# A change to a kernel

A Trainium2 kernel in raw Bass. Each change is traced through the code before it is run; then its result is given, and at the end why.

## The inputs

From the reference program:

~~~python
kernel_name = 'mk_perceiver_d2_seqx_r8_890e76'
~~~

The reference program's inputs, by name, type and shape:

~~~text
x: float32 [32, 64, 256]
ctx_512: float32 [32, 1601, 64]
L0_xattn_Wq: float32 [2048, 256]
L0_xattn_w_kc_q: float32 [16, 128, 192]
L0_xattn_w_kc_kv: float32 [16, 128, 64]
L0_xattn_W_qr: float32 [16, 192, 64]
L0_xattn_W_kr: float32 [16, 64, 64]
L0_xattn_Wo: float32 [256, 2048]
L0_attn_w_qkv: float32 [768, 256]
L0_attn_b_qkv: float32 [768]
L0_attn_w_out: float32 [256, 256]
L0_attn_b_out: float32 [256]
L0_ffn_Wr: float32 [16, 256]
L0_ffn_br: float32 [16]
L0_ffn_W1: float32 [1024, 256]
L0_ffn_W2: float32 [256, 1024]
L1_xattn_Wq: float32 [256, 256]
L1_xattn_Wkv_expand: float32 [512, 64]
L1_xattn_Wout: float32 [256, 256]
L1_attn_Wq: float32 [256, 2048]
L1_attn_bq: float32 [2048]
L1_attn_Wk: float32 [256, 128]
L1_attn_bk: float32 [128]
L1_attn_Wv: float32 [256, 128]
L1_attn_bv: float32 [128]
L1_attn_Wo: float32 [2048, 256]
L1_attn_bo: float32 [256]
L1_ffn_Wr: float32 [256, 8]
L1_ffn_We: float32 [8, 256, 256]
L1_ffn_be: float32 [8, 256]
~~~

## The kernel

This version passes the check below. Parts that the changes do not touch are left out, as marked.

~~~python
from contextlib import ExitStack
import concourse.bass as bass
from concourse import mybir
ALU = mybir.AluOpType
ACT = mybir.ActivationFunctionType
AX = mybir.AxisListType
F32 = mybir.dt.float32
F16 = mybir.dt.float16
I32 = mybir.dt.int32
P = 128
B, S, D = 32, 64, 256
L, DC = 1601, 64
H = 16
TOK = B * S
NT = TOK // P
KT = -(-L // P)
FULL_T = KT - 1
TAIL = L - FULL_T * P
QC = H * S
HH = H // 2
UNITS = 2 * KT
# ... lines 22 to 35 stand in the diff
LAST_VALUES = ((12,), (12,))
HOLD_U = (5, 7)
SUMS_U = (7, 14)
MAX_U = ((6, 9, 11, 15, 17, 19, 21, 24), (5, 8, 10, 13, 15, 19, 21, 23))
INVERT_STEP = (2, 5)
NORM_STEP = (3, 7)
PRODUCT_STEP = (6, 8)
QUERY_STEP = (4, 5)
OUT_STEP = 7
ROPE_K, KEY_LOW_K = (5, 4), (12, 7)
KEY_HIGH_U = (21, 15)
QUERY_U = (15, 18)
OUT_U = 21
SHIFT_U = 24
def rows(t):
    return P if t < FULL_T else TAIL
FIRST_U = 12
SHARED = 1024 * (RING + 2) + 512
class Steps:
    def __init__(self, engine, sem, base=0):
        self.engine, self.sem, self.base, self.n = engine, sem, base, 0
# ... lines 57 to 81 left out
        last = dve.tensor_scalar(out_tiles[t], x_tiles[t], mv[:, t, 0:1], root[:, t:t + 1], ALU.subtract, ALU.mult)
    return last
class First:
    def __init__(self, nc, ctx):
        def sb(name, shape):
            return ctx.enter_context(nc.sbuf_tensor(name, shape, F32))
        def sem(name):
            return ctx.enter_context(nc.semaphore(name))
# ... lines 90 to 103 left out
        self.cols_ready = sem("cols2_ready")
        self.cols_copied = sem("cols2_copied")
        self.att0_in = sem("att0_in")
def part_one(nc, a, x_res, ident, own, own_in, first):
    with ExitStack() as ctx:
        def sb(name, shape, dt=F32):
            return ctx.enter_context(nc.sbuf_tensor(name, shape, dt))
        def sem(name):
            return ctx.enter_context(nc.semaphore(name))
        to_query = sb("to_query", [P, 2, HH, 2, DC])
        to_out = sb("to_out", [P, HH, D])
        y_cols = sb("y_cols", [P, 2, TOK])
        turns = sb("turns", [P, KT, 2, DC])
        raw = [sb(f"raw{j}", [P, KT, DC]) for j in range(2)]
        k_one = [sb(f"k_one{j}", [P, L], F16) for j in range(2)]
        ident16 = sb("ident16", [P, P], F16)
        consts_in = sem("consts_in")
        keys_in = [sem(f"keys_in{j}") for j in range(2)]
        CONSTS = 6
        def load(sp, b, j):
            src = a["ctx"][bass.ds(b, 1), :, :].rearrange("a l d -> (a l) d")
            sp.dma_start(raw[j][:, 0:FULL_T, :], src[0:FULL_T * P, :].rearrange("(p t) d -> p t d", t=FULL_T)).then_inc(keys_in[j], 16)
            sp.dma_start(raw[j][0:TAIL, FULL_T, :], src[FULL_T * P:L, :]).then_inc(keys_in[j], 16)
        products = sb("products", [P, KT, 2, DC])
        kv_next = [sb(f"kv_next{j}", [P, KT, DC]) for j in range(2)]
# ... lines 129 to 134 stand in the diff
        q_max = [sb(f"q_max{j}", [P, HH, S], F16) for j in range(2)]
        q_hi = sb("q_hi", [P, 2, HH, S], F16)
        q_lo = sb("q_lo", [P, 2, HH, S], F16)
        maxes = sb("maxes", [P, QT, 2])
        neg_max = sb("neg_max", [P, QT], F16)
        shift_row = sb("shift_row", [QT, P], F16)
# ... lines 141 to 144 left out
        ones = sb("ones", [P, DC])
        mixed = sb("mixed", [P, HH, 2, S])
# ... lines 147 to 149 left out
        wqr = [rows_of[0:DC, first_of:first_of + HG * 192].rearrange("p (h d) -> p h d", h=HG)
               for rows_of, first_of in ((shared, 2 * H * D), (kv_both[:, :, :, :].rearrange("p j t d -> p (j t d)"), 0))]
        wkr = first.att_w[:, :, :, :].rearrange("p a b q -> p (a b q)")[0:DC, :].rearrange("p (h d) -> p h d", h=H)
        wkv = mixed[:, :, :, :].rearrange("p h j s -> p (h j) s")
        wo = own["wo1"]
# ... lines 155 to 162 stand in the diff
        w_bank = ctx.enter_context(nc.psum_tensor("w_bank", [P, 512], F32))
        ones_made = sem("ones_made")
        products_made = sem("products_made")
        rope_done = sem("rope_done")
# ... lines 167 to 175 stand in the diff
        query_low = sem("query_low")
        query_placed = sem("query_placed")
        max_ready = sem("max_ready")
        max_taken = sem("max_taken")
# ... lines 180 to 183 left out
        score_ready = sem("score_ready")
        exp_done = sem("exp_done")
        value_done = sem("value_done")
# ... lines 187 to 195 left out
        x_in = [sem(f"x_in{g}") for g in range(NG)]
# ... lines 197 to 204 left out
        cols_ready = sem("cols_ready")
        cols_copied = sem("cols_copied")
# ... lines 207 to 216 left out
        dests += [to_out[:, 2 * g:2 * g + 2, :] for g in range(HH // 2)]
        block = ctx.enter_context(nc.Block())
        def exists(b):
            return not isinstance(b, int) or b < B
        def walk(engine, step):
            step(0)
            with engine.Fori(1, NT - 2) as i:
                step(i)
            step(NT - 2)
            step(NT - 1)
        @block.sync
        def _(sp):
            def place_queries(n, j):
                sp.wait_ge(query_low, 2 * ((n - j) // 2) + 2 if isinstance(n, int) else n - j + 2)
                for e in range(2):
                    own_half = slice(DC * e, DC * e + DC)
                    for to in range(2):
                        sp.dma_start(q_both[j][DC * to:DC * to + DC, HH * e:HH * e + HH, :], q_hi[own_half, j, :, :]).then_inc(query_placed, 16)
                    sp.dma_start(q_shift[j][0:DC, HH * e:HH * e + HH, :], q_lo[own_half, j, :, :]).then_inc(query_placed, 16)
            def place_kv(n, j):
                sp.dma_start(kv[j][:, :, :], kv_next[j][:, :, :]).then_inc(kv_placed, 16)
# ... lines 238 to 247 stand in the diff
                             shift_row[:, :]).then_inc(shift_placed, 16)
            def load_next(n, j):
                sp.wait_ge(products_made, n - 1)
                load(sp, n, j)
            def step(i):
# ... lines 253 to 266 stand in the diff
                tiles = slice(GT * g, GT * g + GT)
                sp.dma_start(x_res[:, tiles, :], a["x"].rearrange("(t p) d -> p t d", p=P)[:, tiles, :]).then_inc(x_in[g], 16)
            def place_first_queries(piece):
                heads = slice(4 * piece, 4 * piece + 4)
                sp.wait_ge(query_high, piece + 1)
                sp.dma_start(q_max[0][:, heads, :], q_hi[:, 0, heads, :]).then_inc(q_first_placed, 16)
# ... lines 273 to 281 left out
            sp.dma_start(ident16[:, :], a["ident16"]).then_inc(consts_in, 16)
            for j in range(2):
                sp.dma_start(k_one[j][DC:DC + 1, :], a["key_ones"]).then_inc(consts_in, 16)
                sp.dma_start(raw[j][TAIL:P, FULL_T, :], a["raw_rest"]).then_inc(consts_in, 16)
            load(sp, 0, 0)
            sp.dma_start(wq, a["wq"]).then_inc(wq_in, 16)
            load_x(2)
            load(sp, 1, 1)
            load_x(3)
            sp.dma_start(wkv, a["wkv"]).then_inc(out_weights_in, 16)
# ... lines 292 to 302 stand in the diff
            load_next(3, 1)
            place_shift(0, 0)
            sp.wait_ge(job_ready, len(dests))
            load_own(sp, a, own, own_in)
            walk(sp, step)
            for dst, source in ((first.att_w[:, :, :, :], "att0_w"), (first.att_b[:, :], "att0_b"), (first.block_mask[:, :], "block_mask")):
                sp.dma_start(dst, a[source]).then_inc(first.att0_in, 16)
        @block.gpsimd
        def _(pool):
            def rope(n, j):
                halves = "p t (e d) -> p t e d"
                pool.wait_ge(products_made, n + 1)
                if not (isinstance(n, int) and n < 2):
                    pool.wait_ge(kv_placed, 16 * (n - 1))
                    pool.wait_ge(key_low, n - 1)
                pool.tensor_tensor(kv_next[j][:, :, :].rearrange(halves, e=2), products[:, :, 0, :].rearrange(halves, e=2),
                                   products[:, :, 1, :].rearrange(halves, e=2)[:, :, ::-1, :], ALU.add).then_inc(rope_done, 1)
            def key_lows(n, j):
                pool.wait_ge(key_high, n + 1)
                pool.tensor_tensor(k_split[:, :, 0, :], kv_next[j][:, :, :], k_split[:, :, 1, :], ALU.subtract).then_inc(key_low, 1)
            def step(i):
                for j in range(2):
                    b = 2 * i + j
                    for k in range(1, ADDS + 1):
                        if exists(b + 2) and k == ROPE_K[j]:
                            rope(b + 2, j)
                        if exists(b + 2) and k == KEY_LOW_K[j]:
                            key_lows(b + 2, j)
                        if not exists(b + 1):
                            continue
                        pool.wait_ge(exp_done, UNITS * b + 2 * k + 2)
                        if k == 1:
                            if not (isinstance(b, int) and b < 2):
# ... lines 336 to 346 left out
        def _(act):
            def query_copy(tile, piece):
                act.wait_ge(query_ready, 2 * tile + piece + 1)
                if piece == 0 and not (isinstance(tile, int) and tile == 0):
                    act.wait_ge(query_placed, QUERY_DMAS * 2 * tile)
                    act.wait_ge(q_max_placed[1], 16 * tile)
                    if isinstance(tile, int) and tile == 1:
                        act.wait_ge(q_first_placed, 32)
                    else:
                        act.wait_ge(q_max_placed[0], 16 * (tile - 1))
                act.activation(q_hi[:, :, 4 * piece:4 * piece + 4, :].rearrange("p b a s -> p a b s"),
                               w_bank[:, :].rearrange("p (a b s) -> p a b s", a=4, b=2), ACT.Copy).then_inc(query_high, 1)
# ... lines 359 to 370 stand in the diff
            def hold(b):
                act.wait_ge(value_done, KT * (b + 1))
                if not (isinstance(b, int) and b == 0):
                    act.wait_ge(norm_done, b)
                act.activation(held[:, :], v_bank[:, :], ACT.Copy).then_inc(held_done, 1)
            def first_cols():
                for c in range(2):
                    act.wait_ge(first.cols_ready, c + 1)
                    act.activation(first.y_t[:, c, :], m_bank[0][:, GTOK * c:GTOK * c + GTOK], ACT.Copy).then_inc(first.cols_copied, 1)
            def step(i):
                for j in range(2):
                    b = 2 * i + j
                    behind = not (isinstance(b, int) and b == 0)
                    for u in range(UNITS):
                        k, half = divmod(u, 2)
                        act.wait_ge(score_ready, UNITS * b + u + 1)
                        if half == 0 and (behind or k >= RING):
                            last = k - RING
                            batch = b
                            if last < 0:
                                last = max(t for t in range(k, KT, RING))
                                batch = b - 1
                            act.wait_ge(value_done, KT * batch + last + 1)
                            if last <= ADDS:
                                act.wait_ge(sum_added, ADDS * batch + max(last, 1))
                            else:
                                act.wait_ge(sum_ready, batch + 1)
                        n_rows = rows(k)
# ... lines 399 to 406 stand in the diff
                            query_copy(i + 1, QUERY_U.index(u))
                        if exists(b + 1) and u == SHIFT_U:
                            shift_copy(b + 1)
                        if not exists(b + 1) and u == FIRST_U:
                            first_cols()
            def job(n):
                act.wait_ge(job_ready, n + 1)
                src = job_bank[n][0:dests[n].shape[0], :]
                act.activation(dests[n], src.rearrange("p (h d) -> p h d", d=dests[n].shape[-1]), ACT.Copy).then_inc(job_copied, 1)
            def cols(g):
                for c in range(2):
                    act.wait_ge(cols_ready, 2 * g + c + 1)
                    act.activation(y_cols[:, c, GTOK * g:GTOK * g + GTOK], s_bank[c][:, :], ACT.Copy).then_inc(cols_copied, 1)
            for n in range(4):
                job(n)
            cols(0)
# ... lines 423 to 442 stand in the diff
                act.wait_ge(joined, 2 * s + 1)
                act.activation(first.att_vo[s][:, :, :].rearrange("p k d -> p (k d)"), m_bank[1 - s][:, 0:2 * D], ACT.Copy).then_inc(joined_copied, 1)
        @block.vector
        def _(dve):
            def rope_products(n, j):
                dve.wait_ge(keys_in[j], 32 * ((n - j) // 2 + 1) if isinstance(n, int) else 16 * (n - j) + 32)
                if not (isinstance(n, int) and n == 0):
                    dve.wait_ge(rope_done, n)
                dve.tensor_tensor(products[:, :, :, :], raw[j][:, :, :].unsqueeze(2).broadcast_to([P, KT, 2, DC]), turns[:, :, :, :], ALU.mult).then_inc(products_made, 1)
            def query_lows(tile, piece):
                dve.wait_ge(query_high, 2 * tile + piece + 1)
                heads = slice(4 * piece, 4 * piece + 4)
                dve.tensor_tensor(q_lo[:, :, heads, :].rearrange("p b a s -> p a b s"), w_bank[:, :].rearrange("p (a b s) -> p a b s", a=4, b=2),
                                  q_hi[:, :, heads, :].rearrange("p b a s -> p a b s"), ALU.subtract).then_inc(query_low, 1)
            def take_max(n, s):
                pair, part = divmod(s, 2)
                first, end = KEY_HALVES[part]
                for r in range(2):
                    dve.wait_ge(max_ready, QT * 2 * n + 2 * s + r + 1)
                    g = pair + r * (QT // 2)
                    dve.tensor_reduce(maxes[:, g, part:part + 1], m_bank[r][:, 0:end - first], AX.X, ALU.max).then_inc(max_taken, 1)
# ... lines 464 to 466 left out
            def invert(b):
                dve.wait_ge(sum_ready, b + 1)
                dve.reciprocal(w_bank[:, :], w_bank[:, :]).then_inc(inverted, 1)
            def normalise(b, j):
                dve.wait_ge(inverted, b + 1)
                dve.wait_ge(held_done, b + 1)
                dve.tensor_tensor(mixed[:, :, j, :], held[:, :].rearrange("p (h s) -> p h s", h=HH),
                                  w_bank[:, :].rearrange("p (h s) -> p h s", h=HH), ALU.mult).then_inc(norm_done, 1)
            def add_out(tile):
                dve.wait_ge(out_ready, tile + 1)
                xt = x_res[:, bass.ds(tile, 1), :].rearrange("p a d -> p (a d)")
                dve.tensor_tensor(xt, w_bank[:, 0:D], xt, ALU.add).then_inc(x_added, 1)
            def sum_heads():
                wo1 = own["wo1"]
                dve.wait_ge(own_in, 16 * len(OWN))
# ... lines 482 to 484 left out
                dve.tensor_tensor(own["wo1_sum"][:, :], wo1[:, 0, :], wo1[:, 1, :], ALU.add).then_inc(heads_summed, 1)
            def last_batch(b, j):
                layernorm_rows(dve, Steps(dve, first.ln_steps), [x_res[:, t, :] for t in range(GT)], [first.y[:, t, :] for t in range(GT)],
                               first.stats, first.mv, first.half_var, first.root, first.work).then_inc(first.rows_ready, 1)
                for k in range(1, ADDS + 1):
                    dve.wait_ge(exp_done, UNITS * b + 2 * k + 2)
# ... lines 491 to 500 left out
            def step(i):
                for j in range(2):
                    b = 2 * i + j
                    behind = not (isinstance(b, int) and b == 0)
                    if not exists(b + 1):
                        last_batch(b, j)
                        continue
                    for s in range(STEPS_MAX + 1):
                        if exists(b + 1) and s == STEPS_MAX:
# ... lines 510 to 514 left out
                        if j == 0 and exists(b + 2) and s in QUERY_STEP:
                            query_lows(i + 1, QUERY_STEP.index(s))
                        if j == 0 and behind and s == OUT_STEP:
                            add_out(i - 1)
                        if exists(b + 3) and s == PRODUCT_STEP[j]:
                            rope_products(b + 3, 1 - j)
                        if not exists(b + 2) and s == PRODUCT_STEP[j]:
                            sum_heads()
                        if exists(b + 1) and s < STEPS_MAX:
# ... lines 524 to 531 stand in the diff
            normalise_rows(0)
            normalise_rows(1)
            dve.wait_ge(consts_in, 16 * CONSTS)
            rope_products(0, 0)
            normalise_rows(2)
            rope_products(1, 1)
            normalise_rows(3)
            for piece in range(2):
                query_lows(0, piece)
                for s in range(4 * piece, 4 * piece + 4):
# ... lines 542 to 547 left out
            for s, bo in enumerate((own["bo0"], own["bo1"])):
# ... lines 549 to 552 left out
        def _(pe):
            def queries(tile, piece):
                for pair in range(4):
                    for c in range(2):
                        h = 4 * piece + pair
# ... lines 558 to 573 stand in the diff
                if isinstance(n, int) and n == 0:
                    if s % 4 == 0:
# ... lines 576 to 583 stand in the diff
                    w = min(512, end - first - col)
                    keys = slice(first + col, first + col + w)
                    for r, k_rows in enumerate((k_one[j], k_both[j])):
                        of = slice(DC * r, DC * r + DC)
                        last = pe.matmul(m_bank[r][:, col:col + w], q_max[j][of, 2 * pair:2 * pair + 2, :].rearrange("p h s -> p (h s)"),
# ... lines 589 to 591 left out
            def shift_rows(n):
                pe.wait_ge(shift_known, n + 1)
                pe.matmul(w_bank[0:QT, 0:P], neg_max[:, :], ident16[:, :], start=True, stop=True).then_inc(shift_ready, 1)
            def score(b, j, u):
                t, half = divmod(u, 2)
                keys = slice(P * t, P * t + rows(t))
                heads = slice(HH * half, HH * half + HH)
                out = s_bank[u % 2][0:rows(t), :]
                if not (isinstance(b, int) and b == 0 and u < 2):
                    pe.wait_ge(exp_done, UNITS * b + u - 1)
                if u == 0:
                    pe.wait_ge(query_placed, QUERY_DMAS * (b + 1))
                pe.matmul(out, k_both[j][:, keys], q_both[j][:, heads, :].rearrange("p h s -> p (h s)"), start=True, stop=False)
                if u == 0:
                    pe.wait_ge(shift_placed, 16 * (b + 1))
                pe.matmul(out, k_one[j][0:DC + 1, keys], q_shift[j][0:DC + 1, heads, :].rearrange("p h s -> p (h s)"),
                          start=False, stop=True).then_inc(score_ready, 1)
            def values(b, j, t):
                pe.wait_ge(exp_done, UNITS * b + 2 * t + 2)
                if t == 0:
                    pe.wait_ge(kv_placed, 16 * (b + 1))
                    if not (isinstance(b, int) and b == 0):
                        pe.wait_ge(held_done, b)
                for half in range(2):
                    last = pe.matmul(v_bank[DC * half:DC * half + DC, :], kv[j][0:rows(t), t, :], probs[t % RING][0:rows(t), half, :],
                                     start=(t == 0), stop=(t == KT - 1))
                last.then_inc(value_done, 1)
            def add_keys(b, j):
                pe.wait_ge(sum_added, ADDS * (b + 1))
                pe.wait_ge(ones_made, 1)
                for half in range(2):
                    last = pe.matmul(w_bank[DC * half:DC * half + DC, :], ones[:, :], sums[j][:, half, :], start=True, stop=True)
                last.then_inc(sum_ready, 1)
            def project(tile):
                pe.wait_ge(norm_done, 2 * tile + 2)
                for h in range(HH):
                    last = pe.matmul(w_bank[:, 0:D], mixed[:, h, :, :].rearrange("p j s -> p (j s)"), to_out[:, h, :], start=(h == 0), stop=(h == HH - 1))
                last.then_inc(out_ready, 1)
            def step(i):
                for j in range(2):
                    b = 2 * i + j
                    n = b + 1
                    behind = not (isinstance(b, int) and b == 0)
                    for u in range(UNITS):
                        score(b, j, u)
                        if u == OUT_U and j == 0 and behind:
                            if exists(b + 2):
                                pe.wait_ge(query_low, 2 * i + 4)
                            project(i - 1)
                        if exists(n) and u in MAX_U[j]:
                            find_max(n, 1 - j, MAX_U[j].index(u))
                        if u == LAST_VALUES_U and behind:
                            for t in LAST_VALUES[1 - j]:
                                values(b - 1, 1 - j, t)
# ... lines 646 to 653 stand in the diff
                                pe.wait_ge(x_added, i)
                            elif j == 0:
                                pe.wait_ge(query_low, 2 * i + 4)
                            else:
                                pe.wait_ge(norm_done, b)
                            shift_rows(n)
                        if exists(b + 2) and j == 0 and u in QUERY_U:
                            piece = QUERY_U.index(u)
                            if piece == 1:
                                pe.wait_ge(query_low, 2 * i + 3)
# ... lines 664 to 671 stand in the diff
                pe.wait_ge(max_taken, QT * 2 * B)
                pe.wait_ge(first.rows_ready, 1)
                for c in range(2):
                    for t in range(GT):
                        last = pe.transpose(m_bank[0][:, GTOK * c + P * t:GTOK * c + P * t + P], first.y[:, t, P * c:P * c + P], ident[:, :])
                    last.then_inc(first.cols_ready, 1)
            def join_values():
                pe.wait_ge(own_in, 16 * len(OWN))
                for c in range(2):
                    for k in range(2):
                        last = pe.matmul(m_bank[1][:, D * c:D * c + D], own["wv0"][:, k, P * c:P * c + P], own["wo0"][:, k, :], start=(k == 0), stop=(k == 1))
                last.then_inc(joined, 1)
                for k in range(2):
                    last = pe.matmul(m_bank[1][:, 2 * D:3 * D], own["bv0"][:, k, :], own["wo0"][:, k, :], start=(k == 0), stop=(k == 1))
                last.then_inc(joined, 1)
                pe.wait_ge(heads_summed, 4)
                pe.wait_ge(first.cols_copied, 2)
                for c in range(2):
                    last = pe.matmul(m_bank[0][:, D * c:D * c + D], own["wv1"][:, P * c:P * c + P], own["wo1_sum"][:, :], start=True, stop=True)
                last.then_inc(joined, 1)
                pe.matmul(m_bank[0][:, 2 * D:3 * D], own["bv1"][:, :], own["wo1_sum"][:, :], start=True, stop=True).then_inc(joined, 1)
            def turn_rows(g):
                pe.wait_ge(rows_ready, g + 1)
                for c in range(2):
                    if g >= 1:
                        pe.wait_ge(cols_copied, 2 * (g - 1) + c + 1)
                    for t in range(GT):
                        last = pe.transpose(s_bank[c][:, P * t:P * t + P], y[g][:, t, P * c:P * c + P], ident[:, :])
                    last.then_inc(cols_ready, 1)
            def key_job(c, g):
                for h in range(HG):
                    last = pe.matmul(job_bank[2 * c + g][0:96, DC * h:DC * h + DC], wqr[g][:, h, 96 * c:96 * c + 96], wkr[:, HG * g + h, :], start=True, stop=True)
                last.then_inc(job_ready, 1)
            def joint_job(g):
                for h in range(HG):
                    for c in range(2):
                        last = pe.matmul(job_bank[4 + g][:, DC * h:DC * h + DC], wkc[:, c, HG * g + h, :], qr_kr[c][g][:, h, :], start=(c == 0), stop=(c == 1))
                last.then_inc(job_ready, 1)
            def query_job(p, c, pairs):
                for pair in pairs:
                    for g in range(2):
                        h = HG * g + 4 * p + pair
                        last = pe.matmul(job_bank[6 + 2 * p + c][:, DC * (2 * pair + g):DC * (2 * pair + g) + DC], wq[:, h, P * c:P * c + P], kc_kr[:, h, :], start=True, stop=True)
                if 3 in pairs:
                    last.then_inc(job_ready, 1)
            def out_job(g):
                if g > 0:
                    pe.wait_ge(job_copied, 10 + g)
                for h in range(2 * g, 2 * g + 2):
                    for half in range(2):
                        last = pe.matmul(v_bank[DC * half:DC * half + DC, D * (h - 2 * g):D * (h - 2 * g) + D],
                                         wkv[:, HH * half + h, :], wo[:, HH * half + h, :], start=True, stop=True)
# ... lines 724 to 728 left out
            pe.wait_ge(ident_in, 16)
            turn_rows(0)
            pe.wait_ge(wkc_in, 16)
            pe.wait_ge(job_copied, 4)
# ... lines 733 to 750 stand in the diff
            pe.wait_ge(query_low, 1)
            pe.wait_ge(job_copied, 10)
# ... lines 753 to 759 stand in the diff
            out_job(1)
            find_max(0, 0, 4)
            turn_rows(3)
            out_job(2)
# ... lines 764 to 769 left out
            pe.wait_ge(cols_copied, 2 * NG)
# ... lines 771 to 798 left out
def stage_after(part, r):
    return (part, 1) if r == 0 else ((part + 1) % PARTS, 0)
# ... lines 801 to 810 left out
def part_two(nc, a, out_dram, x_res, ident, own, first):
    with ExitStack() as ctx:
        def sb(name, shape, dt=F32):
            return ctx.enter_context(nc.sbuf_tensor(name, shape, dt))
        def sem(name):
            return ctx.enter_context(nc.semaphore(name))
# ... lines 817 to 834 left out
        bank = [ctx.enter_context(nc.psum_tensor(f"bank{k}", [P, 512], F32)) for k in range(8)]
# ... lines 836 to 856 left out
        cols_ready, cols_copied = first.cols_ready, first.cols_copied
# ... lines 858 to 870 left out
        keep_t = sb("keep_t", [NB0, GTOK], F16)
        hidden = own["wo1"][:, :, :].rearrange("p (c a) d -> p c (a d)", c=HC)
        ctx_first = sb("ctx_first", [P, 2 * GT, 2, S])
        xq = sb("xq", [P, 2, GTOK])
        kept = nc.dram_tensor("kept", (2, NB0, GTOK), F16, kind="Internal").ap()
        masks = [half.bitcast(F16).rearrange("p a (b t) -> p (a b) t", t=GTOK) for half in (lin[:, 2:4, :], xq[:, :, :])]
# ... lines 877 to 916 left out
        mask_placed = [sem(f"mask_placed{part}") for part in range(2)]
# ... lines 918 to 954 left out
        block = ctx.enter_context(nc.Block())
        SCALE = [float(D) ** -0.5, 1.0 / P]
        def x_tile(g, t):
            return x_res[:, bass.ds(g * GT + t, 1), :].rearrange("p a d -> p (a d)")
        def x_tiles(g, t, n):
            return x_res[:, bass.ds(g * GT + t, n), :].rearrange("p a d -> p (a d)")
        @block.sync
        def _(sp):
            def load(g):
                sp.dma_start(ctx_first[:, :, :, :], a["ctx_first"][:, bass.ds(g * 2 * GT, 2 * GT), :, :]).then_inc(first_in, 16)
            def place_keys(g):
                sp.wait_ge(wide_zeroed, 32)
                for c in range(2):
                    sp.wait_ge(xk_copied, 2 * g + c + 1)
                    for h in range(HPC):
                        sp.dma_start(wide_k[c][HD * h:HD * h + HD, :, h, :], xk[HD * h:HD * h + HD, c, :, :]).then_inc(wide_placed[c], 16)
            def place_masks(r, g):
# ... lines 972 to 974 left out
                for part in range(2):
                    for e in range(2):
                        half = slice(HF // NB0 * e, HF // NB0 * e + HF // NB0)
                        rows_of = kept[r, :, :].rearrange("(a c e) t -> a e c t", a=2, e=2)[part, e, :, :]
                        sp.dma_start(masks[part][half, :, :], rows_of.unsqueeze(0).broadcast_to([HF // NB0, HC // 2, GTOK])).then_inc(mask_placed[part], 16)
            def step(i, ahead):
                for r in range(2):
                    place_masks(r, 2 * i + r)
                for r in range(2):
                    place_keys(2 * i + r)
                    if ahead or r == 0:
                        sp.wait_ge(xv_ready, 4 * (2 * i + r) + 4)
                        load(2 * i + r + 1)
                for r in range(2):
                    g = 2 * i + r
                    sp.wait_ge(x_new, 2 * PARTS * i + 2 * PARTS - 1 + r)
                    sp.dma_start(out_dram[bass.ds(g * GTOK, GTOK), :].rearrange("(t p) d -> p t d", p=P), x_res[:, bass.ds(g * GT, GT), :]).then_inc(stored, 16)
            sp.dma_start(pair_v[:, :, :, :], a["pair_v"]).then_inc(pair_v_const, 16)
            load(0)
# ... lines 994 to 996 left out
            with sp.Fori(0, NG // 2 - 1) as i:
                step(i, True)
            step(NG // 2 - 1, False)
            sp.wait_ge(stored, 16 * NG)
        @block.gpsimd
        def _(pool):
            def step(i, is_last):
                def add_row(s, r):
                    pool.wait_ge(rows_ready, 2 * PARTS * i + 6 * s + r + 1)
                    pool.sem_inc(pool_passed, 1)
                    rows = x_res[:, bass.ds((2 * i + r) * GT, GT), :]
# ... lines 1008 to 1018 left out
            with pool.Fori(0, NG // 2 - 1) as i:
                step(i, False)
            step(NG // 2 - 1, True)
        @block.scalar
        def _(act):
            def copy_cols(n, part, r):
                for c in range(2):
                    act.wait_ge(cols_ready, 2 * n + c + 1)
                    act.activation(y_t[r][:, c, :], bank[COL_BANKS[part][r][c]][:, :], ACT.Copy).then_inc(cols_copied, 1)
            def step(i, is_last):
                def cols_of_next(part, r):
                    if not (is_last and part == PARTS - 1 and r == 1):
                        copy_cols(2 * PARTS * i + 2 * part + r + 1, *stage_after(part, r))
                def attention(s, r):
# ... lines 1033 to 1041 left out
                    act.activation(vals[:, 0:2, :].rearrange("p t d -> p (t d)"), bank[6][:, :], ACT.Copy).then_inc(vals_copied, 1)
# ... lines 1043 to 1047 left out
                    for h in range(2):
                        two = slice(2 * P * h, 2 * P * h + 2 * P)
                        act.wait_ge(att_turned, 2 * n + h + 1)
                        act.activation(att_pt[:, two], bank[1 - h][:, two], ACT.Copy).then_inc(att_turned_copied, 1)
                    cols_of_next(3 * s, r)
                def copy_keys(g, banks):
                    for c in range(2):
                        act.wait_ge(xk_ready, 2 * g + c + 1)
                        act.activation(xk[:, c, :, :].rearrange("p b s -> p (b s)"), bank[banks[c]][:, :], ACT.Copy).then_inc(xk_copied, 1)
                def feed_forward(r):
# ... lines 1058 to 1060 left out
                    for c in range(HC):
                        act.wait_ge(hidden_ready, HC * g + c + 1)
                        act.activation(hidden[:, c, :], bank[3 + c % 2][:, :], ACT.Gelu).then_inc(gelu_done, 1)
                        if c == 3:
                            act.wait_ge(keep_turned, g + 1)
                            act.activation(keep_t[:, :], bank[7][0:NB0, :], ACT.Copy).then_inc(keep_copied, 1)
                    cols_of_next(1, r)
                def cross_attention(r):
                    g = 2 * i + r
                    for c in range(2):
                        act.wait_ge(xq_ready, 2 * g + c + 1)
                        act.activation(xq[:, c, :], bank[c][:, :], ACT.Copy).then_inc(xq_copied, 1)
                    def place_values(k):
                        act.wait_ge(xv_ready, 4 * g + k + 1)
                        for e in range(2):
                            own_rows = slice(S * e, S * e + S)
                            last = act.activation(pair_v[own_rows, 2 * k:2 * k + 2, :, HD * e:HD * e + HD],
                                                  bank[XV_BANKS[k]][own_rows, :].rearrange("p (b a e d) -> p b a e d", b=2, a=HPC, e=2)[:, :, :, e, :], ACT.Copy)
# ... lines 1079 to 1082 left out
                    for n in range(SM + 2):
                        if n >= 2:
                            act.wait_ge(xpt_ready, SM * g + n - 1)
                            act.activation(xpt[n % 2][:, :, :].rearrange("p a q -> p (a q)"), bank[XPT_BANKS[n % 2]][:, :], ACT.Copy).then_inc(xpt_copied, 1)
# ... lines 1087 to 1094 left out
                    act.activation(xot[:, 0, :], bank[XOT_BANKS[0]][:, :], ACT.Copy).then_inc(xot_by_act, 1)
                    cols_of_next(2, r)
                def mix_experts(r):
# ... lines 1098 to 1101 left out
                    act.activation(gate_t[:, :], bank[7][0:NE, :], ACT.Copy).then_inc(gate_copied, 1)
# ... lines 1103 to 1115 left out
            with act.Fori(0, NG // 2 - 1) as i:
                step(i, False)
            step(NG // 2 - 1, True)
        @block.vector
        def _(dve):
            square = "p (t i j) -> p t i j"
            def step(i, is_last):
                def normalised(part, r):
                    n = 2 * PARTS * i + 2 * part + r
                    g = 2 * i + r + (2 if part == PARTS else 0)
                    if part > 0:
# ... lines 1127 to 1131 left out
                def normalise_other(part, r):
                    if r == 0:
                        normalised(part, 1)
                    elif part + 1 < PARTS or not is_last:
                        normalised(part + 1, 0)
# ... lines 1137 to 1259 left out
            with dve.Fori(0, NG // 2 - 1) as i:
                step(i, False)
            step(NG // 2 - 1, True)
        @block.tensor
        def _(pe):
            def tile(t):
                return slice(P * t, P * t + P)
            def turn_cols(n, part, r):
                pe.wait_ge(rows_ready, n + 1)
                for c in range(2):
                    for t in range(GT):
                        last = pe.transpose(bank[COL_BANKS[part][r][c]][:, tile(t)], y[r][:, t, P * c:P * c + P], ident[:, :])
                    last.then_inc(cols_ready, 1)
            def step(i, is_last):
# ... lines 1274 to 1276 left out
                def take_cols(part, r):
                    pe.wait_ge(cols_copied, 2 * (2 * PARTS * i + 2 * part + r) + 2)
                def banks_free(part, r):
                    if part + r > 0 or is_last:
                        pe.wait_ge(x_new, 2 * PARTS * i + 2 * part + r)
# ... lines 1282 to 1324 left out
                def keys_of_context(g, banks):
# ... lines 1326 to 1328 left out
                    for c in range(2):
                        pe.matmul(bank[banks[c]][:, :], x_wk[DC * c:DC * c + DC, P * c:P * c + P], ctx_first[DC * c:DC * c + DC, :, 0, :], start=True, stop=True).then_inc(xk_ready, 1)
# ... lines 1331 to 1490 left out
OWN = {"wv0": [P, 2, D],
# ... lines 1492 to 1495 left out
def load_own(sp, a, own, own_in):
    for name in OWN:
        sp.dma_start(own[name][tuple(slice(None) for _ in OWN[name])], a[name]).then_inc(own_in, 16)
def bass_perceiver_two_layers(nc, a, out):
    with ExitStack() as ctx:
        x_res = ctx.enter_context(nc.sbuf_tensor("x_res", [P, NT, D], F32))
        ident = ctx.enter_context(nc.sbuf_tensor("ident", [P, P], F32))
        own = {name: ctx.enter_context(nc.sbuf_tensor(name, shape, F32)) for name, shape in OWN.items()}
        own["wo1_sum"] = ctx.enter_context(nc.sbuf_tensor("wo1_sum", [P, D], F32))
        first = First(nc, ctx)
        own_in = ctx.enter_context(nc.semaphore("own_in"))
# ... lines 1507 to 1537 left out
    first = i["ctx_512"][:, :S, :].transpose(2, 0, 1)
# ... lines 1539 to 1571 left out
~~~

## The check

Each version is built for the chip and then run in the instruction-level simulator with its race detector on. The run must end, and the outputs must be finite and agree with the reference within bounds. A version can fail by a data race, a semaphore race, a deadlock, NaN or inf, wrong values, a read of memory that it has not written, or a refusal by the build. The simulator fills memory that was never written with NaN and refuses most reads of bytes that still belong to an earlier tile. The race detector takes semaphore waits and drains, with what follows from them, as order. Queue order serves between TensorE's matmuls and transposes, except in the row-tile case below; on another engine it does not order a compute instruction's write after an earlier compute instruction's read, whatever the distance. It also counts as data races, when nothing orders them, two engines on one PSUM bank and 32-partition quadrant, reads included; two matmuls from different row tiles of one tiling mode into one bank and quadrant; and two Pool instructions in which different Q7 cores both read or both write the same 16 partitions, the cores being counted from each operand's start partition. A wait on an engine's compute instruction covers its earlier compute instructions. Most reads of SBUF or PSUM bytes last written under another tensor's name are refused, padding included.

## Change 1, to the kernel above

~~~diff
--- before.py
+++ after.py
@@ -22,14 +22,12 @@
 QT = QC // P
 STEPS_MAX = QT
 KEY_HALVES = ((0, 801), (801, 1601))
-TURNS = ((0, 8), (8, KT))
 RING = 7
 ADDS = KT - 1
 GT = 4
 NG = NT // GT
 GTOK = GT * P
 EPS = 1e-5
-TURN_U = (0, 3)
 VALUES_U = ({10: (0, 1, 2, 3), 13: (4,), 23: (5,), 24: (6, 7, 8), 25: (9, 10, 11)},
             {9: (0,), 12: (1,), 17: (2, 3), 20: (4, 5), 22: (6,), 24: (7, 8), 25: (9, 10, 11)})
 LAST_VALUES_U = 1
@@ -129,6 +127,7 @@
         kv_both = sb("kv_both", [P, 2, KT, DC])
         kv = [kv_both[:, j, :, :] for j in range(2)]
         k_split = sb("k_split", [P, KT, 2, DC], F16)
+        k_turned = sb("k_turned", [P, KT, P], F16)
         k_both = [sb(f"k_both{j}", [P, L], F16) for j in range(2)]
         q_both = [sb(f"q_both{j}", [P, H, S], F16) for j in range(2)]
         q_shift = [sb(f"q_shift{j}", [P, H, S], F16) for j in range(2)]
@@ -155,8 +154,8 @@
         qr_kr = [[piece[0:96, :, :].rearrange("p k (a d) -> p (k a) d", d=DC) for piece in pair]
                  for pair in (first.att_vo, (own["wv0"], own["wo0"]))]
         kc_kr = first.y_t[:, :, :].rearrange("p c (a d) -> p (c a) d", d=DC)
-        y_rest = sb("y_rest", [P, 2, GT, D])
-        y = [first.y[:, :, :], y_rest[:, 0, :, :], y_rest[:, 1, :, :], first.y[:, :, :]]
+        y_rest = sb("y_rest", [P, GT, D])
+        y = [first.y[:, :, :], y_rest[:, :, :], first.y[:, :, :], y_rest[:, :, :]]
         m_bank = [ctx.enter_context(nc.psum_tensor(f"m_bank{k}", [P, 1024], F32)) for k in range(2)]
         s_bank = [ctx.enter_context(nc.psum_tensor(f"s_bank{k}", [P, 512], F32)) for k in range(2)]
         v_bank = ctx.enter_context(nc.psum_tensor("v_bank", [P, 512], F32))
@@ -167,9 +166,8 @@
         key_high = sem("key_high")
         key_low = sem("key_low")
         kv_placed = sem("kv_placed")
-        turned_ready = sem("turned_ready")
         keys_turned = sem("keys_turned")
-        k_one_placed = [sem(f"k_one_placed{piece}") for piece in range(2)]
+        keys_placed = sem("keys_placed")
         q_max_placed = [sem(f"q_max_placed{j}") for j in range(2)]
         query_ready = sem("query_ready")
         query_high = sem("query_high")
@@ -238,10 +236,18 @@
             def place_maximum_queries(n, j):
                 sp.wait_ge(query_high, 2 * ((n - j) // 2) + 2 if isinstance(n, int) else n - j + 2)
                 sp.dma_start(q_max[j][:, :, :], q_hi[:, j, :, :]).then_inc(q_max_placed[j], 16)
-            def place_key_highs(n, j, piece):
-                first, end = P * TURNS[piece][0], min(P * TURNS[piece][1], L)
-                sp.wait_ge(keys_turned, 2 * n + piece + 1)
-                sp.dma_start(k_one[j][0:DC, first:end], k_both[j][DC:P, first:end]).then_inc(k_one_placed[piece], 16)
+            def turn_keys(n):
+                sp.wait_ge(key_low, n + 1)
+                if not (isinstance(n, int) and n == 0):
+                    sp.wait_ge(keys_placed, 32 * n)
+                sp.dma_start(k_turned[:, :, :], k_split[:, :, :, :].rearrange("p t a d -> p (t a d)"), transpose=True).then_inc(keys_turned, 16)
+            def place_keys(n, j):
+                sp.wait_ge(keys_turned, 16 * (n + 1))
+                if not (isinstance(n, int) and n < 2):
+                    sp.wait_ge(score_ready, UNITS * (n - 1))
+                turned = k_turned[:, :, :].rearrange("p t k -> p (t k)")
+                sp.dma_start(k_one[j][0:DC, :], turned[DC:P, 0:L]).then_inc(keys_placed, 16)
+                sp.dma_start(k_both[j][:, :], turned[:, 0:L]).then_inc(keys_placed, 16)
             def place_shift(n, j):
                 sp.wait_ge(shift_copied, n + 1)
                 sp.dma_start(q_shift[j][DC:DC + 1, :, :].rearrange("p h s -> p (h s)"),
@@ -253,14 +259,15 @@
                 for j in range(2):
                     b = 2 * i + j
                     if exists(b + 1):
-                        for piece in range(2):
-                            place_key_highs(b + 1, 1 - j, piece)
+                        place_keys(b + 1, 1 - j)
                         place_kv(b + 1, 1 - j)
                         place_queries(b + 1, 1 - j)
                     if exists(b + 4):
                         load_next(b + 4, j)
                     if exists(b + 2):
                         place_maximum_queries(b + 2, j)
+                    if exists(b + 2):
+                        turn_keys(b + 2)
                     if exists(b + 1):
                         place_shift(b + 1, 1 - j)
             def load_x(g):
@@ -292,11 +299,12 @@
             sp.dma_start(wo[:, :, :], a["wo"]).then_inc(out_weights_in, 16)
             sp.wait_ge(rope_done, 1)
             sp.wait_ge(job_ready, 4)
+            turn_keys(0)
             place_kv(0, 0)
-            for piece in range(2):
-                place_key_highs(0, 0, piece)
+            place_keys(0, 0)
             for piece in range(2):
                 place_first_queries(piece)
+            turn_keys(1)
             place_maximum_queries(1, 1)
             place_queries(0, 0)
             load_next(2, 0)
@@ -359,12 +367,8 @@
             def key_highs(b, j):
                 act.wait_ge(rope_done, b + 1)
                 if not (isinstance(b, int) and b == 0):
-                    act.wait_ge(turned_ready, 2 * b)
+                    act.wait_ge(keys_turned, 16 * b)
                 act.activation(k_split[:, :, 1, :], kv_next[j][:, :, :], ACT.Copy).then_inc(key_high, 1)
-            def turned_copy(n, j, piece):
-                first, end = P * TURNS[piece][0], min(P * TURNS[piece][1], L)
-                act.wait_ge(turned_ready, 2 * n + piece + 1)
-                act.activation(k_both[j][:, first:end], w_bank[:, :].bitcast(F16)[:, 0:end - first], ACT.Copy).then_inc(keys_turned, 1)
             def shift_copy(n):
                 act.wait_ge(shift_ready, n + 1)
                 act.activation(shift_row[:, :], w_bank[0:QT, 0:P], ACT.Copy).then_inc(shift_copied, 1)
@@ -399,8 +403,6 @@
                         act.activation(probs[k % RING][0:n_rows, half, :], s_bank[u % 2][0:n_rows, :], ACT.Exp).then_inc(exp_done, 1)
                         if u == HOLD_U[j] and behind:
                             hold(b - 1)
-                        if exists(b + 1) and u in TURN_U:
-                            turned_copy(b + 1, 1 - j, TURN_U.index(u))
                         if exists(b + 2) and u == KEY_HIGH_U[j]:
                             key_highs(b + 2, j)
                         if exists(b + 2) and j == 0 and u in QUERY_U:
@@ -423,20 +425,20 @@
             job(4)
             key_highs(0, 0)
             job(5)
-            turned_copy(0, 0, 0)
             job(6)
-            turned_copy(0, 0, 1)
             job(7)
             query_copy(0, 0)
+            cols(1)
+            key_highs(1, 1)
             job(8)
             job(9)
             query_copy(0, 1)
-            for g in range(1, NG):
+            job(10)
+            for g in range(2, NG):
                 cols(g)
                 job(9 + g)
             job(13)
             shift_copy(0)
-            key_highs(1, 1)
             walk(act, step)
             hold(B - 1)
             for s in range(2):
@@ -524,8 +526,8 @@
                             take_max(b + 1, s)
             def normalise_rows(g):
                 dve.wait_ge(x_in[g], 16)
-                if g == NG - 1:
-                    dve.wait_ge(cols_ready, 2)
+                if g >= 2:
+                    dve.wait_ge(cols_ready, 2 * (g - 1))
                 layernorm_rows(dve, Steps(dve, ln_steps, LN_STEPS * g), [x_res[:, GT * g + t, :] for t in range(GT)], [y[g][:, t, :] for t in range(GT)],
                                first.stats, first.mv, first.half_var, first.root, first.work).then_inc(rows_ready, 1)
             dve.memset(ones[:, :], 1.0).then_inc(ones_made, 1)
@@ -558,16 +560,6 @@
                         last = pe.matmul(w_bank[:, P * pair:P * pair + P], to_query[:, c, h, :, :].rearrange("p e d -> p (e d)"),
                                          y_cols[:, c, bass.ds(tile * P, P)], start=(c == 0), stop=(c == 1))
                 last.then_inc(query_ready, 1)
-            def turn_keys(n, piece):
-                first, end = TURNS[piece]
-                if piece == 0:
-                    pe.wait_ge(key_low, n + 1)
-                else:
-                    pe.wait_ge(keys_turned, 2 * n + 1)
-                for t in range(first, end):
-                    last = pe.transpose(w_bank[:, :].bitcast(F16)[:, P * (t - first):P * (t - first) + P],
-                                        k_split[:, t, :, :].rearrange("p a d -> p (a d)"), ident16[:, :])
-                last.then_inc(turned_ready, 1)
             def find_max(n, j, s):
                 pair, part = divmod(s, 2)
                 first, end = KEY_HALVES[part]
@@ -576,8 +568,8 @@
                         pe.wait_ge(q_first_placed, 4 * s + 16)
                 elif s == 0:
                     pe.wait_ge(q_max_placed[j], 8 * n + 8 * j)
-                if s < 2:
-                    pe.wait_ge(k_one_placed[s], 16 * (n + 1))
+                if s == 0:
+                    pe.wait_ge(keys_placed, 32 * (n + 1))
                 if not (isinstance(n, int) and n == 0 and s == 0):
                     pe.wait_ge(max_taken, QT * 2 * n + 2 * s)
                 for col in range(0, end - first, 512):
@@ -646,8 +638,6 @@
                         for t in VALUES_U[j].get(u, ()):
                             values(b, j, t)
                         if u == SUMS_U[j] and behind:
-                            if exists(n):
-                                pe.wait_ge(keys_turned, 2 * n + 2)
                             add_keys(b - 1, 1 - j)
                         if exists(n) and u == SHIFT_U:
                             if j == 0 and behind:
@@ -664,8 +654,6 @@
                             elif behind:
                                 pe.wait_ge(norm_done, b)
                             queries(i + 1, piece)
-                        if exists(n) and u in TURN_U:
-                            turn_keys(n, TURN_U.index(u))
                         if not exists(n) and u == FIRST_U:
                             turn_first()
             def turn_first():
@@ -733,18 +721,16 @@
             for g in range(2):
                 joint_job(g)
             pe.wait_ge(consts_in, 16 * CONSTS)
-            turn_keys(0, 0)
             pe.wait_ge(wq_in, 16)
             pe.wait_ge(job_copied, 6)
             query_job(0, 0, range(4))
-            turn_keys(0, 1)
             query_job(0, 1, range(4))
-            pe.wait_ge(keys_turned, 2)
+            turn_rows(1)
             pe.wait_ge(job_copied, 8)
             queries(0, 0)
-            pe.wait_ge(cols_copied, 2)
             query_job(1, 0, range(4))
             find_max(0, 0, 0)
+            pe.wait_ge(cols_copied, 4)
             query_job(1, 1, range(0, 2))
             find_max(0, 0, 1)
             query_job(1, 1, range(2, 4))
@@ -753,7 +739,6 @@
             queries(0, 1)
             find_max(0, 0, 2)
             pe.wait_ge(out_weights_in, 32)
-            turn_rows(1)
             out_job(0)
             find_max(0, 0, 3)
             turn_rows(2)
~~~

### Trace

1. The hunks, in order.
   - Constants: `TURNS` and `TURN_U` go.
   - Buffers: `k_turned` [P, 13, P] F16 is added. `y_rest` shrinks to one group, so y[0] and y[2] are `first.y`, and y[1] and y[3] are `y_rest`.
   - Semaphores: `turned_ready` and `k_one_placed` go, `keys_placed` comes, and `keys_turned` is now counted by DMA.
   - SP: `turn_keys` (DMA transpose) and `place_keys` (two DMAs) replace `place_key_highs`, in the step and in the prologue.
   - ACT: `turned_copy` goes, `key_highs` waits `keys_turned`, and the prologue is reordered.
   - DVE: `normalise_rows` waits for g >= 2.
   - PE: `turn_keys` goes with its waits, `find_max` waits `keys_placed`, `add_keys` loses a wait, and `turn_rows(1)` moves forward.

2. Space and legality. `k_turned` adds 13*128*2 = 3328 bytes per partition and `y_rest` frees 4096, so the total shrinks. The transpose is issued by SP, its dtype is 2 bytes, it covers 128 partitions and it writes SBUF. The Trainium skill's DMA page asks for HWDGE, a 2-byte dtype, a multiple of 16 partitions and 32-byte alignment, among others. The addresses are not printed. All printed transposes are on the one SP stream.

3. Layout. `k_split` [key p, t, a, d] turned gives partition a*64+d, then t, then key. Lows land on rows 0:64 and highs on 64:128. `k_one[j][0:DC, :]` takes `turned[DC:P, 0:L]`, and the ones row 64 is left alone. The tail rows 65..127 of tile 12 come from `raw_rest`, so the source is written. The values fit the old arrangement.

4. Can `k_split` or `k_turned` be overwritten early? `key_highs(b)` waits `keys_turned` 16b, the transpose of b-1. `turn_keys(n)` waits `keys_placed` 32n, the full count of the previous pairs. `place_keys(n)` waits 16(n+1). For n = 0, 1, 2 the waits are 16, 32, 48 and 32, 64, all full counts with no later increment in flight. There is no race on either buffer and no semaphore race.

5. `k_both[j]` and `k_one[j]`. Readers for n-2 are `score(n-2)` and the earlier `find_max(n-2)`. `place_keys(n)` waits `score_ready` 26*(n-1), which is 26 for n=2. Those are all the scores of batch 0, and the maxima precede them on PE. Closed.

6. `w_bank` without the turns. `shift_rows(n)` at u=24 is read by `shift_copy`. In the next batch score u=0 waits `shift_placed` 16*(b+1), which follows that copy. `add_keys` at u=7 or 14 comes later. `queries` at u=15 waits `norm_done` b. With b=0 the same shift wait covers it. The wait removed from `add_keys` is not missed.

7. Prologue order, a possible cycle?
   - `normalise_rows(2)` needs `cols_ready` 2 (`turn_rows(0)`), and `rope_products(1)` follows. `normalise_rows(3)` needs 4 (`turn_rows(1)`, which needs `rows_ready` 2 and `cols_copied` 2). Both y reuses are covered.
   - ACT `key_highs(1, 1)` needs `rope_done` 2 and `keys_turned` 16. SP `turn_keys(0)` needs `key_low` 1, from ACT's earlier `key_highs(0, 0)`.
   - PE `find_max(0,0,0)` needs `keys_placed` 32 and `q_first_placed` 16, neither behind a PE instruction still to come.
   - SP `turn_keys(1)` needs `key_low` 2, from ACT `key_highs(1, 1)`. Jobs 10 to 13 and `cols` 2 and 3 come in PE's order.
   No cycle appears. Whether job 8 shares `s_bank` with `turn_rows(1)` depends on the `job_bank` lines left out. The `cols_copied` 4 wait stands only before job 9, so nothing can be claimed there.

8. The loop for a cycle. In batch b SP waits for `key_low` b+3 before `place_shift(b+1)`. The pool makes it at k=12 or 7, after exps of the same batch and ACT's `key_highs` at u=21 or 15. None of these needs `shift_placed` of b+1. Closed.

9. The waits that left with `place_key_highs`. In the step it stood just before `place_kv(b + 1, 1 - j)`, whose whole body is `sp.dma_start(kv[j][:, :, :], kv_next[j][:, :, :]).then_inc(kv_placed, 16)`, without a wait. What then keeps it off the previous readers of `kv[j]`, the `values(b-1)` matmuls of equal parity?
   - Before: SP waited `keys_turned` 2n+2 with n=b+1. ACT gave it in `turned_copy` at u=3 of batch b, after PE's second turn at u=3. PE had issued `values(b - 1, 1 - j, 12)` at `LAST_VALUES_U` = 1 of that batch. So every value matmul of b-1 was done.
   - Now: `place_keys(b+1)` waits `keys_turned` 16*(b+2) and `score_ready` 26*b.

10. Numbers for b=1. SP runs `place_keys(2, 0)`, then `place_kv(2, 0)` writing `kv[0]`. It waits `keys_turned` 48 (transpose of keys 2, from `key_low` 3 in batch 0) and `score_ready` 26, the score at u=25 of batch 0. Just before, `place_shift(1)` waited `shift_copied` 2, from u=24 of batch 0. PE issues t = 9, 10, 11 of `values(0)` after the u=25 score, and t=12 only after score u=1 of batch 1. These read `kv[0][.., t, :]`. `score_ready` 26 covers only PE work up to that score, so four tiles of reads stay unordered with the DMA write.

11. Could another wait supply the order? `place_keys`' own DMAs are not waited before `place_kv`. SP waits `value_done` nowhere in the printed step, and `key_low` 3 comes from pool work in batch 0. `place_queries` waits stand after `place_kv`. In the middle, b=10, `score_ready` 260 again leaves t=9..12 of batch 9 open. The last trip, b=30, writes `kv[1]` for 31 against `values(29)` in the same way. At b=0 `kv[1]` has no earlier value reader.

12. `place_queries` and `q_shift` after the same removal: `score(b-1)` read them, and `score_ready` 26*b covers that. Only `kv` is exposed.

13. Weighing. The transposed key path holds and no deadlock shows. The unseen `job_bank` mapping and alignment remain small risks. The write of `kv[0]` by `place_kv(2, 0)` has no order after `values(0)` of tiles 9 to 12, on any schedule, since no wait makes it. The race detector should report this SBUF access pair first, ahead of any wrong value.

Verdict before the run: it fails with a data race (chance of passing: 4 in 100).

### Result

The version failed with a semaphore race.

~~~text
SemaphoreRace: SP (I-120) increments semaphore 122:query_placed from 96 to 112 and is not ordered after PE (I-2688)'s wait for it >= 96, which can be met by SP (I-92) (incremented it to 16), SP (I-93) (incremented it to 32), SP (I-94) (incremented it to 48), SP (I-95) (incremented it to 64), SP (I-96) (incremented it to 80), SP (I-97) (incremented it to 96) and also by SP (I-93) (incremented it to 32), SP (I-94) (incremented it to 48), SP (I-95) (incremented it to 64), SP (I-96) (incremented it to 80), SP (I-97) (incremented it to 96) and this update: on hardware the wait may pass after either.
~~~

## Trying a fix

The message says that SP's I-120 may raise `query_placed` from 96 to 112 before PE's wait for 96 is met, so it could stand in for I-92. I-120 is the first DMA of `place_queries(1, 1)`; the wait is likely that of `score(0, 0, 0)`. Formerly `keys_turned` 4, given at u=3 of batch 0, put SP after that wait. Now `place_keys(1, 1)` skips `score_ready` for n < 2, and `query_low` 2 comes from the prologue. Later trips wait only for 26*b, the previous batch's scores, which also leaves the `kv` race of steps 9 and 10. A repair must order SP after u=0 and after tile 12 of `values(b-1)`, issued at u=1. The score of u=2, count 26*b+3, covers both ahead of every DMA of the step.

~~~diff
--- before.py
+++ after.py
@@ -244,6 +244,6 @@
             def place_keys(n, j):
                 sp.wait_ge(keys_turned, 16 * (n + 1))
-                if not (isinstance(n, int) and n < 2):
-                    sp.wait_ge(score_ready, UNITS * (n - 1))
+                if not (isinstance(n, int) and n == 0):
+                    sp.wait_ge(score_ready, UNITS * (n - 1) + 3)
                 turned = k_turned[:, :, :].rearrange("p t k -> p (t k)")
                 sp.dma_start(k_one[j][0:DC, :], turned[DC:P, 0:L]).then_inc(keys_placed, 16)
~~~

For n=1 the wait is 3, for n=2 it is 29: the score of u=2, which PE issues after the `query_placed` wait and after tile 12 of the previous batch's values. Both the semaphore race and the `kv` race close. No cycle should arise, since that score needs nothing from SP's current step and the old order waited until u=3. The remaining risk is a later fault that this stop hid, such as the transpose's layout or the new `w_bank` order. Chance of passing: 83 in 100.

The patched version passed the check.

The run confirms that the patched order satisfies the check; the patched version was not run on a chip. It cures the `query_placed` fault. The `kv` race was never reported, and no run tested it alone.

"Later trips wait only for 26*b" is too broad: at odd b, `query_low` b+3 follows `query_copy`, which had waited for the queries placed so far. "A repair must order SP after u=0" is too strict for the semaphore: a wait by SP for `query_placed` at `QUERY_DMAS * (b + 1)` before `place_queries` would order its increments after those that PE's wait counted. The value of `QUERY_DMAS` is not printed; the six DMAs of `place_queries`, 16 each, give the message's 96. The key DMAs give up their start before u=2, which they did not need to lose.

## Why change 1 failed

The deciding rule is the message's: an increment that a wait did not count must come after that wait, or after the increments that it counted. The Trainium skill's DMA page backs it for the chip: early completions of a later DMA can fill an earlier one's count on a shared semaphore. PE could then read `q_both[0]` or `q_shift[0]` before the data lands, so a chip could compute wrong scores.

The trace in hindsight. Step 12 went wrong in "Only `kv` is exposed." It was right about the destination buffers but never checked the counter `query_placed`. Step 4 tested for semaphore races only on the key semaphores. Setting the consumer's wait beside the next batch's first increment would have shown the gap at b=0.

Step 9 rightly found the ordering that left with `place_key_highs`, but followed it to `kv` alone. The `kv[0]` overwrite of steps 9 to 11 is likely real, though no run reported it. The patched version leaves no such gap: at b=1 it waits for `score_ready` 29, a score issued after tile 12 of `values(0)`. Step 13 ranked this race first, although the query increment stands a batch earlier.

To carry over. When a change removes or moves a wait ahead of increments of a counting semaphore, check for each trip, the first included, that every increment which a consumer's wait does not count follows that wait, or the increments which it counted, as well as checking the buffers.
